# A change to a kernel

A Trainium2 kernel in raw Bass. Each change is traced through the code before it is run; then its result is given, and at the end why.

## The inputs

The reference program's inputs, by name, type and shape:

~~~text
x: float32 [32, 64, 128]
ctx_1024: float32 [32, 64, 128]
mask_1x1xSxS2_fk1: float32 [1, 1, 64, 64]
L0_attn_W_in: float32 [128, 2320]
L0_attn_conv_w: float32 [256, 4]
L0_attn_conv_b: float32 [256]
L0_attn_delta_param: float32 [16]
L0_attn_W_gate: float32 [128, 256]
L0_attn_norm_w: float32 [256]
L0_attn_W_out: float32 [256, 128]
L0_xattn_Wq: float32 [128, 128]
L0_xattn_bq: float32 [128]
L0_xattn_Wk: float32 [128, 128]
L0_xattn_bk: float32 [128]
L0_xattn_Wv: float32 [128, 128]
L0_xattn_bv: float32 [128]
L0_xattn_Wo: float32 [128, 128]
L0_xattn_bo: float32 [128]
L0_ffn_w_gate: float32 [16, 128]
L0_ffn_w1_e: float32 [16, 64, 128]
L0_ffn_w3_e: float32 [16, 64, 128]
L0_ffn_w2_e: float32 [16, 128, 64]
L0_ffn_w1_s: float32 [128, 128]
L0_ffn_w3_s: float32 [128, 128]
L0_ffn_w2_s: float32 [128, 128]
L1_attn_w_qkv: float32 [128, 384]
L1_attn_w_out: float32 [128, 128]
L1_attn_b_out: float32 [128]
L1_xattn_Wq: float32 [128, 128]
L1_xattn_Wkv: float32 [128, 256]
L1_xattn_Wout: float32 [128, 128]
L1_xattn_bout: float32 [128]
L1_ffn_proj_w: float32 [8, 128]
L1_ffn_proj_b: float32 [8]
L1_ffn_expert_bias: float32 [8]
L1_ffn_fc1_w: float32 [8, 256, 128]
L1_ffn_fc1_b: float32 [8, 256]
L1_ffn_fc2_w: float32 [8, 128, 256]
L1_ffn_fc2_b: float32 [8, 128]
L1_ffn_sh1_w: float32 [512, 128]
L1_ffn_sh1_b: float32 [512]
L1_ffn_sh2_w: float32 [128, 512]
L1_ffn_sh2_b: float32 [128]
~~~

## The kernel

This version passes the check below. Parts that the changes do not touch are left out, as marked.

~~~python
from contextlib import ExitStack
import concourse.bass as bass
from concourse import mybir
F32 = mybir.dt.float32
BF16 = mybir.dt.bfloat16
I32 = mybir.dt.int32
ALU = mybir.AluOpType
ACT = mybir.ActivationFunctionType
AX = mybir.AxisListType.X
P = 128
SEQ = 64
TOKENS = 2048
CHUNK = 512
NCH = TOKENS // CHUNK
TILES = CHUNK // P
# ... lines 16 to 20 left out
def build(nc, dram, out, where_c, where_w):
    with ExitStack() as ctx:
        _program(nc, ctx, dram, out, where_c, where_w)
def _program(nc, ctx, dram, out, where_c, where_w):
    def sb(name, shape, dt=F32):
        return ctx.enter_context(nc.sbuf_tensor("sb_" + name, shape, dt))
    def sem(name):
        return ctx.enter_context(nc.semaphore(name))
    bank = [ctx.enter_context(nc.psum_tensor(f"bank{k}", [P, 512], F32)) for k in range(8)]
# ... lines 30 to 36 stand in the diff
        return const_sb[:, a:a + n]
    def const_bf(name):
        return const(name).bitcast(BF16)
    def w(stage, name):
        a, n = where_w[stage][name]
        a -= 0 if stage else skip0
        return w_sb[stage][:, a:a + n]
    ident, centre, mean = const("ident"), const("centre"), const("mean")
    xs = sb("xs", [P, CHUNK])
# ... lines 46 to 49 left out
    s_x0 = sem("first_x_loaded")
# ... lines 51 to 62 left out
    s_xs = sem("x_copied")
    def wait(eng, s, value):
        if isinstance(value, int) and value <= 0:
            return
        eng.wait_ge(s, value + 1 if any(s is one_ahead for one_ahead in (s_x, s_lnv, s_cen, s_t1, s_zt)) else value)
    def settled(eng):
        eng.wait_ge(s_const, 16)
    def cols(c):
        return xT[:, bass.ts(c, CHUNK)] if isinstance(c, int) else xT[:, bass.ds(c * CHUNK, CHUNK)]
# ... lines 72 to 77 left out
    def norm_pe_var(pe, t):
        wait(pe, s_sq, t + 1)
        pe.matmul(bank[7][:], mean, sq[:], start=True, stop=True).then_inc(s_var, 1)
    def norm_act_square(act, t, centred=None):
        if centred is None:
            wait(act, s_resid, t + 1)
            act.activation(sq[:], resid[:], ACT.Square).then_inc(s_sq, 1)
        else:
            wait(act, s_cen, t + 1)
            act.activation(sq[:], centred, ACT.Square).then_inc(s_sq, 1)
    def norm_act_rstd(act, t, load=True):
# ... lines 89 to 91 left out
        act.activation(lnv[:], bank[7][:], ACT.Ln, bias=eps_ln[:]).then_inc(s_lnv, 1)
        wait(act, s_lnv, t + 1)
        wait(act, s_x, t)
        act.activation(rstd[:], lnv[:], ACT.Exp, scale=-0.5).then_inc(s_rstd, 1)
    def norm_dve_scale(dve, t, c, centred=None):
        wait(dve, s_rstd, t + 1)
        settled(dve)
        dve.tensor_tensor(cols(c), resid[:] if centred is None else centred, rstd[:], ALU.mult).then_inc(s_x, 1)
    def nothing(part):
# ... lines 101 to 104 left out
    def is_first(c):
        return isinstance(c, int) and c == 0
    def is_last(c):
        return isinstance(c, int) and c == NCH - 1
    def run(eng, fronts, pres, tails, opening):
        hook = nothing
        for front, pre, tail in zip(fronts, pres, tails):
            front(0, hook, lambda piece: pre(1, piece))
            with eng.Fori(1, NCH - 1) as c:
                front(c, lambda part: tail(c - 1, part), lambda piece: pre(c + 1, piece))
            front(NCH - 1, lambda part: tail(NCH - 2, part), opening if front is fronts[-1] else nothing)
            hook = lambda part, tail=tail: tail(NCH - 1, part)
        return hook
    after_prep = sb("centring", [P, 41])
    bcol, bcen, wmean = after_prep[:, 0:4], after_prep[:, 4:8], after_prep[:, 8:41]
# ... lines 120 to 122 left out
    to_centre = [(1, "wo", 0, 1), (2, "w2", 0, 9), (3, "wo", 0, 1), (4, "wo", 0, 1), (5, "s2", 0, 4), (5, "f2", 0, 8),
# ... lines 124 to 127 left out
    def fold_mean(n):
        at = sum(t[3] for t in to_centre[:n])
        return wmean[:, at:at + to_centre[n][3]]
    eps_ln = sb("eps_ln", [P, 1])
    eps_rms = sb("eps_rms", [P, 1])
# ... lines 133 to 136 left out
    def carve(start):
        at = [start]
        def take(n):
            at[0] += n
            assert at[0] <= 24624, at[0]
            return arena[:, at[0] - n:at[0]]
        return take
# ... lines 144 to 153 stand in the diff
    xcv = take(2 * SEQS * (SEQ + 3)).rearrange("p (m b t) -> p m b t", m=2, b=SEQS)
# ... lines 155 to 164 stand in the diff
    dtz = sb("dtz", [P, NH, NH])
    dta = sb("dta", [P, NH, NH])
# ... lines 167 to 178 stand in the diff
    s_zero = sem("zeros_set")
    s_v, s_vev = sem("v_ready"), sem("v_copied")
    s_xp, s_xcv = sem("x_projected"), sem("x_padded")
    s_cv, s_th, s_si = sem("taps_done"), sem("tanh_done"), sem("silu_done")
    s_gp, s_gt = sem("gate_projected"), sem("gate_tanh")
    s_tr, s_xbd = sem("x_transposed"), sem("x_by_batch")
    s_R, s_l, s_L = sem("decay_operand"), sem("decay_exponent"), sem("decay_exp")
    s_g, s_m, s_y = sem("g_ready"), sem("m_ready"), sem("y_ready")
    s_yg, s_ysq = sem("y_gated"), sem("y_squared")
    s_ss, s_po, s_rl, s_rms, s_t1 = (sem("y_square_sums"), sem("mixer_projected"), sem("rms_log"), sem("rms_ready"),
                                     sem("mixer_scaled"))
    def seqs(ap, b):
# ... lines 191 to 198 stand in the diff
    qg = take(4 * CHUNK).rearrange("p (g n) -> p g n", g=4)
# ... lines 200 to 206 left out
    qb, kb, bo1, mneg = sb("qb", [P, 4]), sb("kb", [P, 4]), sb("bo1", [P, 1]), sb("mneg", [P, SEQ])
# ... lines 208 to 216 left out
    take = carve(12000)
# ... lines 218 to 238 left out
    take = carve(0)
# ... lines 240 to 254 left out
                                                sem("window_inverse"), sem("window_weights"), sem("window_added"))
# ... lines 256 to 258 left out
    s_hs_read, s_wl, s_wb = sem("head_sums_read"), sem("window_log_sum"), sem("window_bounds")
    take = carve(6700)
# ... lines 261 to 263 left out
    take = carve(11840)
# ... lines 265 to 301 left out
    take = carve(0)
# ... lines 303 to 305 left out
    take = carve(6700)
# ... lines 307 to 352 left out
    SCALE_AT = {(2, 13): 0, (3, 5): 1, (3, 13): 2}
# ... lines 354 to 363 stand in the diff
        sync.dma_start(ctxT[:], dram["ctx"]).then_inc(s_ctx, 16)
        for n in range(1, STAGES):
            sync.dma_start(w_sb[n][:], dram[f"w{n}"]).then_inc(s_w[n], 16)
        for c in range(NCH):
            wait(sync, s_x, NCH * (STAGES - 1) + c + 1)
            done = NORM_ORDER[c]
            sync.dma_start(out[:, bass.ts(done, CHUNK)], xT[:, bass.ts(done, CHUNK)]).then_inc(s_out, 16)
        sync.wait_ge(s_out, 16 * NCH)
    @block.gpsimd
    def _(pool):
        def centre_weights():
            for n, (stage, name, first, many) in enumerate(to_centre):
                pool.wait_ge(s_wsum, n + 1)
                v, m = fold_tiles(stage, name, first, many), fold_mean(n)
                pool.tensor_scalar(m, m, -1.0 / 128, None, ALU.mult).then_inc(s_fold, 1)
# ... lines 379 to 385 stand in the diff
        def front0(c, hook, nxt):
            if not is_first(c):
                hook(0)
            for k in range(TILES):
                wait(pool, s_l, 8 * c + 2 * k - 2)
                a = la[:, 4 * c + k, :] if isinstance(c, int) else la[:, bass.ds(4 * c + k, 1), :].rearrange("p a h -> p (a h)")
                settled(pool)
                pool.tensor_tensor(decay[k % 2], a.unsqueeze(2).to_broadcast([P, NH, SEQ]),
                                   const("upto").unsqueeze(1).to_broadcast([P, NH, SEQ]), ALU.mult).then_inc(s_R, 1)
            if is_first(c):
                centre_weights()
        def tail0(c, part):
# ... lines 398 to 406 stand in the diff
                pool.wait_ge(s_y, TILES * NCH)
# ... lines 408 to 414 left out
        def pre3(c, piece):
            if piece == 4:
                wait(pool, s_wi, c + 1)
                pool.tensor_tensor(winv3, winv3, in_ab, ALU.mult).then_inc(s_wb, 1)
                wait(pool, s_wb, c + 1)
# ... lines 420 to 438 left out
        def stage4():
            pool.wait_ge(s_const, 16)
            for h in range(HALVES):
# ... lines 442 to 444 left out
                for j in range(4):
                    pool.tensor_tensor(qx4[:, half_rows(h), j, :], q,
                                       const("inner")[:, j:j + 1].unsqueeze(2).to_broadcast([P, 4, SEQ]), ALU.mult).then_inc(s_qx4, 1)
        setup_pool()
        run(pool, [front0, front1, front2, front3], [no_pre, no_pre, no_pre, pre3], [tail0, tail1, tail2, tail3], nothing)
        stage4()
    @block.scalar
    def _(act):
# ... lines 453 to 462 stand in the diff
            act.activation(la[:], bank[6][:, 0:256].rearrange("p (i h) -> p i h", i=NH), ACT.Abs).then_inc(s_dte, 1)
            act.wait_ge(s_dte, 2)
            act.activation(dtl[:], dta[:], ACT.Exp, scale=-1.0).then_inc(s_dte, 1)
# ... lines 466 to 493 stand in the diff
                wait(act, s_si, 2 * c)
                act.activation(th[:, m], xh[:, m], ACT.Tanh).then_inc(s_th, 1)
# ... lines 496 to 512 stand in the diff
                act.activation(Ls[u % 2].rearrange("p h t -> p (h t)"), bank[2 + u % 2][:], ACT.Exp).then_inc(s_L, 1)
# ... lines 514 to 526 stand in the diff
                norm_act_square(act, c, bank[6][:])
            if part == 2:
                norm_act_rstd(act, c, load=False)
        def pre1(c, piece):
            if piece == 0:
                wait(act, s_s, 8 * c)
                wait(act, s_kp, c + 1)
                for j in range(4):
                    act.activation(kx[:, :, j, :], bank[2][:].rearrange("p (b t) -> p b t", b=SEQS), ACT.Identity,
                                   scale=const("inner")[:, j:j + 1], bias=kb[:, j:j + 1]).then_inc(s_kx, 1)
            if piece == 1:
                wait(act, s_pv, 4 * c)
                for q, bk in enumerate((5, 0)):
                    wait(act, s_vp, 2 * c + q + 1)
                    for h2 in range(2):
                        for i in range(2):
                            r, o = slice(64 * h2, 64 * h2 + 64), 16 * i + 8 * h2
                            act.activation(vx[r, 4 * q:4 * q + 4, i, :, o:o + 8],
                                           bank[bk][r, :].rearrange("p (b g r) -> p b g r", b=4, g=4)[:, :, :, o:o + 8],
                                           ACT.Copy).then_inc(s_vx, 1)
        def front1(c, hook, nxt):
            if is_first(c):
                act.wait_ge(s_p1, 3)
                act.wait_ge(s_y, TILES * NCH)
# ... lines 551 to 554 left out
            def inverse(k):
                wait(act, s_pv, 4 * c + k + 1)
                wait(act, s_o, 4 * c + k - 1)
                act.activation(rden[k % 2], bank[1][:, P:2 * P], ACT.Ln).then_inc(s_dl, 1)
                wait(act, s_dl, 4 * c + k + 1)
                act.activation(rden[k % 2], rden[k % 2], ACT.Exp, scale=-1.0).then_inc(s_rd, 1)
            for i in range(8 + 2):
                if i >= 5 and i % 2 == 1:
                    inverse((i - 5) // 2)
                if i >= 2:
# ... lines 565 to 568 left out
                    act.activation(probT[k % 2][:, 2 * (u % 2):2 * (u % 2) + 2].rearrange("p g i n -> p (g i n)"),
                                   bank[0 if u % 2 else 5][:], ACT.Copy).then_inc(s_pt, 1)
# ... lines 571 to 587 left out
        def pre2(c, piece):
            if piece == 0:
                wait(act, s_lg, c + 1)
                wait(act, s_rc, R_OPS * c)
                act.activation(rt[:].rearrange("p k e -> p (k e)"), bank[4][:, 0:64], ACT.Tanh, scale=0.5).then_inc(s_rt, 1)
            if piece == 1:
                wait(act, s_ctp, c + 1)
                wait(act, s_cb, 8 * c)
                act.activation(combT[0:48, 0:CHUNK], bank[4][0:48, :].bitcast(BF16)[:, 0:CHUNK], ACT.Copy).then_inc(s_ct, 1)
# ... lines 597 to 626 left out
        def pre3(c, piece):
            if piece == 0:
                for n, dst in enumerate((lq, lk[:, :, 2:2 + SEQ])):
# ... lines 630 to 632 left out
                    act.activation(dst, src, ACT.Copy, scale=128.0 ** -0.5 if n == 0 else 1.0).then_inc(s_c3, 1)
# ... lines 634 to 648 left out
            if piece == 4:
                wait(act, s_ws, 2 * c + 2)
                wait(act, s_wn, c)
                act.activation(winv3, wden, ACT.Ln).then_inc(s_wl, 1)
# ... lines 653 to 678 left out
        def k_copy4(h):
            wait(act, s_k4, h + 1)
            wait(act, s_t4, 4 * (2 * h - 4))
            act.activation(k4[h % 3], bank[4][:].rearrange("p (b t) -> p b t", b=4), ACT.Copy).then_inc(s_kx4, 1)
# ... lines 683 to 688 left out
        def v_by_head4(h):
            wait(act, s_v4, h + 1)
            wait(act, s_pv4, 2 * h - 2)
            for j in range(4):
                act.activation(vx4[:, half_rows(h), j, :, 8 * j:8 * j + 8],
                               bank[4][:].rearrange("p (b g r) -> p b g r", b=4, g=4)[:, :, :, 8 * j:8 * j + 8],
                               ACT.Copy).then_inc(s_vx4, 1)
# ... lines 696 to 701 left out
        def maxima_copy4(k):
            wait(act, s_tm4, k + 1)
            wait(act, s_t4, 4 * k - 4)
            act.activation(maxT4[k % 2], turned4, ACT.Copy).then_inc(s_mt4, 1)
# ... lines 706 to 737 left out
        def shared5(c, hook):
# ... lines 739 to 742 left out
            for n in range(4):
                wait(act, s_sf1, 4 * c + n + 1)
                wait(act, s_sf2, 4 * c + n - 3)
                act.activation(act5[n], bank[n][:], ACT.Gelu, bias=w(5, "sb1")[:, n:n + 1]).then_inc(s_sge, 1)
                if c == 0 and n == 0:
# ... lines 748 to 751 left out
                    act.activation(sg5, zt, ACT.Tanh, scale=0.5).then_inc(s_th5, 1)
        def gelu_ahead5(m):
            wait(act, s_f1, m + 1)
            wait(act, s_fd, m - 7)
            act.activation(gelu_ahead[m % 8], up_bank(0, m)[:], ACT.Gelu, bias=w(5, "b1")[:, m % 16:m % 16 + 1]).then_inc(s_ge, 1)
        def out_ahead5(q):
            wait(act, s_fd, 2 * q + 2)
            act.activation(out5[q], bank[6 + q % 2][:], ACT.Copy).then_inc(s_eo, 1)
        def gelu_up5(c, i):
            wait(act, s_f1, 16 * c + i + 1)
            wait(act, s_h5, 16 * (c - AHEAD) + i - 3)
            act.activation(act5[i % 4], up_bank(c, i)[:], ACT.Gelu, bias=w(5, "b1")[:, i:i + 1]).then_inc(s_ge, 1)
# ... lines 764 to 799 left out
    def _(dve):
        def setup_dve():
            dve.memset(eps_ln[:], LN_EPS).then_inc(s_eps, 1)
            dve.memset(eps_rms[:], RMS_EPS).then_inc(s_eps, 1)
# ... lines 804 to 806 left out
            dve.wait_ge(s_const, 16)
# ... lines 808 to 817 stand in the diff
            dt = bank[6][:, 0:256].rearrange("p (i h) -> p i h", i=NH)
            dve.tensor_tensor(dtz[:], dt, w(0, "delta").unsqueeze(1).to_broadcast([P, NH, NH]), ALU.add).then_inc(s_dtc, 1)
# ... lines 820 to 822 left out
            dve.wait_ge(s_dtc, 3)
# ... lines 824 to 832 stand in the diff
            for i in range(8):
                m, k = i % 2, (3, 0, 1, 2)[i // 2]
                x = xcv[:, m, :, k:k + SEQ]
# ... lines 836 to 844 left out
            for m in range(2):
                wait(dve, s_th, 2 * c + m + 1)
                wait(dve, s_tr, 2 * c)
                dve.scalar_tensor_tensor(out=xa[:, m].rearrange("p k n -> p (k n)"),
# ... lines 849 to 862 stand in the diff
                wait(dve, s_L, 8 * c + u + 1)
                wait(dve, s_y, 4 * c + k - 1)
# ... lines 865 to 872 stand in the diff
                    dve.tensor_reduce(fold_mean(u), fold_tiles(stage, name, first, many), AX, ALU.add).then_inc(s_wsum, 1)
            if is_first(c):
                dve.wait_ge(s_bv, 1)
                dve.wait_ge(s_w[5], 16)
# ... lines 877 to 882 stand in the diff
                dve.tensor_copy(bcen, bank[7][:, 4:8]).then_inc(s_bcp, 1)
        def tail0(c, part):
            if part == 0:
# ... lines 886 to 888 left out
                dve.tensor_tensor(resid[:], bank[7][:], rms_r, ALU.mult).then_inc(s_t1, 1)
                wait(dve, s_t1, c + 1)
                settled(dve)
                dve.tensor_tensor(resid[:], resid[:], cols(c), ALU.add).then_inc(s_resid, 1)
            if part == 1:
                norm_dve_scale(dve, c, c, bank[6][:])
        def pre1(c, piece):
            if piece == 0:
# ... lines 897 to 899 left out
                dve.tensor_copy(cdup, ctx_c.rearrange("p (b t) -> p b t", b=SEQS).unsqueeze(2)
                                .to_broadcast([P, SEQS, 2, SEQ])).then_inc(s_cd, 1)
# ... lines 902 to 907 left out
        def front1(c, hook, nxt):
            if is_first(c):
# ... lines 910 to 912 left out
                dve.tensor_tensor(qb[:], const("group"), w(1, "bq").to_broadcast([P, 4]), ALU.mult).then_inc(s_p1, 1)
                dve.tensor_tensor(kb[:], const("inner"), w(1, "bk").to_broadcast([P, 4]), ALU.mult).then_inc(s_p1, 1)
                dve.tensor_scalar(mneg[:], w(1, "mask"), -1000000000.0, None, ALU.mult).then_inc(s_p1, 1)
                dve.wait_ge(s_p1, 3)
                dve.wait_ge(s_y, TILES * NCH)
# ... lines 918 to 920 left out
            def masked(u):
                wait(dve, s_s, 8 * c + u + 1)
                wait(dve, s_tp, 8 * c + u - 2)
                dve.tensor_tensor(prob[u % 3].rearrange("p (h t) -> p h t", h=8),
                                  bank[2 + u % 3][:].rearrange("p (h t) -> p h t", h=8),
                                  mneg[:].unsqueeze(1).to_broadcast([P, 8, SEQ]), ALU.add).then_inc(s_ms, 1)
# ... lines 927 to 929 left out
            def less_max(u):
                wait(dve, s_mx, 8 * c + u + 1)
                s = prob[u % 3].rearrange("p (h t) -> p h t", h=8)
                dve.tensor_tensor(s, s, rowmax[u % 3][:].unsqueeze(2).to_broadcast([P, 8, SEQ]), ALU.subtract).then_inc(s_sb, 1)
# ... lines 934 to 1470 left out
        stage5(stage4(run(dve, [front0, front1, front2, front3], [no_pre, pre1, pre2, pre3], [tail0, tail1, tail2, tail3], opening4)))
# ... lines 1472 to 1484 stand in the diff
            pe.wait_ge(s_w[0], 16)
            for i in range(NH):
                mm = pe.matmul(bank[6][:, i * NH:(i + 1) * NH], xT[:, i * P:(i + 1) * P], w(0, "w_dt"),
# ... lines 1488 to 1510 stand in the diff
            if is_first(c):
# ... lines 1512 to 1526 stand in the diff
            def l_g(k):
                wait(pe, s_R, 4 * c + k + 1)
                for half in range(2):
                    u = 2 * k + half
                    if k == 0:
                        wait(pe, s_gt, 2 * c + 1 + half)
                    else:
                        wait(pe, s_L, 8 * c + u - 1)
                    pe.matmul(bank[2 + half][:].rearrange("p (h t) -> p h t", h=8), ident_bf,
                              const_bf("acausal").unsqueeze(1).to_broadcast([P, 8, SEQ]), start=True, stop=False)
# ... lines 1537 to 1564 stand in the diff
                if k:
                    y(k - 1)
            if is_first(c):
                pe.wait_ge(s_fold, 2)
                pe.wait_ge(s_dtc, 4)
                pe.matmul(bank[7][:, 0:1], w(1, "wo"), w(1, "bv"), start=True, stop=True).then_inc(s_bv, 1)
            y(TILES - 1)
            if is_first(c):
                pe.wait_ge(s_bcol, 4)
# ... lines 1574 to 1590 stand in the diff
            if part == 2:
                norm_pe_var(pe, c)
        def pre1(c, piece):
            if piece == 0:
                ctx_c = ctxT[:, bass.ts(c, CHUNK)] if isinstance(c, int) else ctxT[:, bass.ds(c * CHUNK, CHUNK)]
                wait(pe, s_ms, 8 * c - 2)
                wait(pe, s_x, c + 1)
                pe.matmul(bank[4][:], w(1, "wq"), cols(c), start=True, stop=True).then_inc(s_qp, 1)
# ... lines 1599 to 1608 left out
        def front1(c, hook, nxt):
            if is_first(c):
                pe.wait_ge(s_yg, 2 * NCH)
                pe.wait_ge(s_L, 8 * NCH)
                pe.wait_ge(s_m, 8 * NCH)
# ... lines 1614 to 1672 left out
        def tail1(c, part):
            t = NCH + c
            if part == 0:
                wait(pe, s_o, 4 * c + 4)
                wait(pe, s_lnv, t)
                pe.matmul(bank[7][:], w(1, "wo"), attn, start=True, stop=True).then_inc(s_po1, 1)
            if part == 2:
# ... lines 1680 to 1686 stand in the diff
                mm.then_inc(s_lg, 1)
            if piece == 1:
# ... lines 1689 to 1691 left out
                for k in range(TILES):
# ... lines 1693 to 1695 left out
        def front2(c, hook, nxt):
            if is_first(c):
                pe.wait_ge(s_pt, 8 * NCH)
                pe.wait_ge(s_o, TILES * NCH)
# ... lines 1700 to 1703 left out
            for n in range(9 + 2):
                if n < 9:
# ... lines 1706 to 1711 left out
                    pe.matmul(bank[n % 2][:], w1v[:, i, :], cols(c), start=True, stop=True).then_inc(s_g2, 1)
# ... lines 1713 to 1716 left out
                    pe.matmul(bank[2 + n % 2][:], w3v[:, i, :], cols(c), start=True, stop=True).then_inc(s_u2, 1)
# ... lines 1718 to 1752 left out
        def pre3(c, piece):
            if piece == 0:
                wait(pe, s_hs_read, 2 * c)
                wait(pe, s_x, 2 * NCH + c + 1)
                for n in range(3):
                    if n == 2:
                        wait(pe, s_c3, 3 * c)
                    pe.matmul(bank[2 + n][:], w(3, "wqkv")[:, n * P:(n + 1) * P], cols(c), start=True, stop=True).then_inc(s_q3, 1)
# ... lines 1761 to 1815 left out
        def rows(g):
            return slice(32 * g, 32 * g + 32)
# ... lines 1818 to 1833 left out
        def scores4(k, half):
# ... lines 1835 to 1840 left out
            if k > 0:
                wait(pe, s_kx4, 5 * ((k - 1) // 2) + 1)
                wait(pe, s_qx4, 4 * ((k - 1) // 2) + 4)
                wait(pe, s_e4, 4 * (k - 1) - 2 + 2 * half)
# ... lines 1845 to 1961 left out
        def tail4(c, part):
            t = 4 * NCH + c
            if part == 0:
# ... lines 1965 to 1967 left out
                pe.matmul(bank[7][:], w(4, "wo"), attn4[c % 2], start=True, stop=True).then_inc(s_po4, 1)
            if part == 2:
# ... lines 1970 to 1976 stand in the diff
                mm.then_inc(s_lg5, 1)
# ... lines 1978 to 1980 left out
        def shared5(c, hook, it):
            for n in range(8):
                if n < 4:
                    wait(pe, s_sge, 4 * c + n - 3)
                    pe.matmul(bank[n][:], s1v[:, n, :], cols(c), start=True, stop=True).then_inc(s_sf1, 1)
# ... lines 1986 to 1994 left out
        def up_ahead5(m):
# ... lines 1996 to 1999 left out
            pe.matmul(up_bank(0, m)[:], f1v[:, m % 16, :], cols(m // 16), start=True, stop=True).then_inc(s_f1, 1)
# ... lines 2001 to 2046 left out
        def up5(c, i):
            wait(pe, s_ge, 16 * c + i - 3)
            pe.matmul(up_bank(c, i)[:], f1v[:, i, :], cols(c), start=True, stop=True).then_inc(s_f1, 1)
# ... lines 2050 to 2110 left out
def _layouts(np, a):
    B, S, D = a["x"].shape
    T = B * S
    f32 = np.float32
    def col(v):
        return np.ascontiguousarray(v).reshape(-1, 1)
    def rows(v):
        return np.broadcast_to(np.ascontiguousarray(v).reshape(1, -1), (128, v.size))
    def pad128(m):
        out = np.zeros((128, m.shape[1]), f32)
        out[:m.shape[0]] = m
        return out
    W_in = a["L0_attn_W_in"]
# ... lines 2124 to 2144 stand in the diff
              bq=col(a["L0_xattn_bq"]), bk=col(a["L0_xattn_bk"]), bv=col(a["L0_xattn_bv"]), bo=col(a["L0_xattn_bo"]),
              mask=np.concatenate([m, m], 0))
    def up(e, s):
        return np.concatenate([e.reshape(16 * 64, 128).T, s.T], 1)
    w2e = a["L0_ffn_w2_e"].transpose(0, 2, 1).reshape(8, 128, 128).transpose(1, 0, 2).reshape(128, -1)
    w3 = dict(wr=a["L0_ffn_w_gate"].T, w1=up(a["L0_ffn_w1_e"], a["L0_ffn_w1_s"]), w3=up(a["L0_ffn_w3_e"], a["L0_ffn_w3_s"]),
              w2=np.concatenate([w2e, a["L0_ffn_w2_s"].T], 1))
    w4 = dict(wqkv=a["L1_attn_w_qkv"], wo=a["L1_attn_w_out"], bo=col(a["L1_attn_b_out"]))
    w5 = dict(wq=a["L1_xattn_Wq"], wk=a["L1_xattn_Wkv"][:, :128], wv=a["L1_xattn_Wkv"][:, 128:], wo=a["L1_xattn_Wout"],
              bo=col(a["L1_xattn_bout"]))
    w6 = dict(wr=a["L1_ffn_proj_w"].T, br=rows(a["L1_ffn_proj_b"]), be=rows(a["L1_ffn_expert_bias"]),
# ... lines 2156 to 2159 left out
              s2=a["L1_ffn_sh2_w"].T.reshape(4, 128, 128).transpose(1, 0, 2).reshape(128, -1), sb2=col(a["L1_ffn_sh2_b"]))
    return {"x": a["x"].reshape(T, D).T, "ctx": a["ctx_1024"].reshape(T, D).T}, [w1, w2, w3, w4, w5, w6]
def _constants(np):
# ... lines 2163 to 2165 left out
    s, b = p % 64, p // 64
    out = {}
# ... lines 2168 to 2175 stand in the diff
    out["group"] = (c[:, None] // 32 == np.arange(4)[None, :]) / np.sqrt(8.0)
    out["inner"] = (c[:, None] // 8) % 4 == np.arange(4)[None, :]
    o64 = np.zeros((128, 2, 32))
# ... lines 2179 to 2182 left out
    o128 = np.zeros((128, 4, 32))
# ... lines 2184 to 2188 left out
    at = np.arange(64)[None, :]
# ... lines 2190 to 2194 left out
    for part in range(3):
# ... lines 2196 to 2199 left out
    for part in range(3):
# ... lines 2201 to 2220 left out
def _pack(np, parts):
    at, where = 0, {}
# ... lines 2223 to 2226 left out
def kernel(**inputs):
# ... lines 2228 to 2234 left out
    where_w = []
# ... lines 2236 to 2245 left out
~~~

## The check

Each version is built for the chip and then run in the instruction-level simulator with its race detector on. The run must end, and the outputs must be finite and agree with the reference within bounds. A version can fail by a data race, a semaphore race, a deadlock, NaN or inf, wrong values, a read of memory that it has not written, or a refusal by the build. The simulator fills memory that was never written with NaN and refuses most reads of bytes that still belong to an earlier tile.

## Change 1, to the kernel above

~~~diff
--- before.py
+++ after.py
@@ -30,7 +30,7 @@
     xT = sb("xT", [P, TOKENS])
     ctxT = sb("ctxT", [P, TOKENS])
     const_sb = sb("consts", [P, sum(n for _, n in where_c.values())])
-    skip0 = where_w[0]["wcT"][0] + where_w[0]["wcT"][1]
+    skip0 = where_w[0]["wC"][0] + where_w[0]["wC"][1]
     w_sb = [sb(f"w{n}", [P, sum(k for _, k in w.values()) - (0 if n else skip0)]) for n, w in enumerate(where_w)]
     def const(name):
         a, n = where_c[name]
@@ -144,10 +144,9 @@
     ident_bf = const_bf("ident_bf")
     NH, HD = 16, 16
     take = carve(0)
-    V = take(NH * CHUNK).rearrange("p (h n) -> p h n", h=NH)
-    wbT = V[:, 0:2, :].rearrange("p h n -> p (h n)")[:, 0:1024].rearrange("p (h n) -> p h n", n=P)
-    wcT = V[:, 2:4, :].rearrange("p h n -> p (h n)")[:, 0:1024].rearrange("p (h n) -> p h n", n=P)
-    KT = take(NH * P).rearrange("p (h n) -> p h n", h=NH)
+    BC = take(NH * CHUNK).rearrange("p (i n) -> p i n", i=NH)
+    bc_w = take(NH * P)
+    bc_w_tiles = bc_w.rearrange("p (i n) -> p i n", i=NH)
     decay = [take(NH * SEQ).rearrange("p (h t) -> p h t", h=NH) for _ in range(2)]
     Ls = [take(8 * SEQ).rearrange("p (h t) -> p h t", h=8) for _ in range(2)]
     Ms = [take(NH * SEQ).rearrange("p (h t) -> p h t", h=NH) for _ in range(2)]
@@ -155,10 +154,12 @@
     xh = take(2 * CHUNK).rearrange("p (m b t) -> p m b t", m=2, b=SEQS)
     th = take(2 * CHUNK).rearrange("p (m b t) -> p m b t", m=2, b=SEQS)
     xa = take(2 * CHUNK).rearrange("p (m k n) -> p m k n", m=2, k=TILES)
-    xbd = take(TILES * NH * 32).rearrange("p (k h b d) -> p k h b d", k=TILES, h=NH, b=2)
-    gt = take(TILES * 4 * SEQ).rearrange("p (k j t) -> p k j t", k=TILES, j=4)
-    yg = take(TILES * 4 * SEQ).rearrange("p (k j t) -> p k j t", k=TILES, j=4)
-    ysq = take(TILES * 4 * SEQ).rearrange("p (k j t) -> p k j t", k=TILES, j=4)
+    x_tok = take(TILES * NH * 32)
+    x_heads = x_tok.rearrange("p (k h e) -> p k h e", k=TILES, h=NH)
+    x_pairs = x_tok.rearrange("p (k g r e) -> p k g r e", k=TILES, g=NH // 2, r=2)
+    gt = take(2 * CHUNK).rearrange("p (b m k t) -> p b m k t", b=2, m=2, k=TILES)
+    yg = take(2 * CHUNK).rearrange("p (m k b t) -> p m k b t", m=2, k=TILES, b=2)
+    ysq = take(2 * CHUNK).rearrange("p (m k b t) -> p m k b t", m=2, k=TILES, b=2)
     rms_l = sb("rms_l", [P, CHUNK])[:]
     rms_r = sb("rms_r", [P, CHUNK])[:]
     la = sb("la", [P, NH, NH])
@@ -167,12 +168,9 @@
     dtl = sb("dtl", [P, NH, NH])
     cw = sb("cw", [P, 10])
     w0v = dict(w_x=w(0, "w_x").rearrange("p (m n) -> p m n", m=2),
-               w_gate=w(0, "w_gate").rearrange("p (b j n) -> p b j n", b=2, j=4),
-               w_out=w(0, "w_out").rearrange("p (b j n) -> p b j n", b=2, j=4))
-    rows_of = const("rows_of").rearrange("p (b n) -> p b n", b=2)
-    s_bc = sem("wb_wc_loaded")
-    s_kt = sem("head_products_ready")
-    s_ktc = sem("head_products_copied")
+               w_gate=w(0, "w_gate").rearrange("p (m n) -> p m n", m=2),
+               w_out=w(0, "w_out").rearrange("p (m n) -> p m n", m=2))
+    s_wb, s_wc = sem("wb_loaded"), sem("wc_loaded")
     s_dt = sem("dt_ready")
     s_dtc = sem("dt_chain")
     s_dte = sem("dt_softplus")
@@ -191,8 +189,7 @@
         return ap.rearrange("p (k b t) -> p k b t", k=TILES, b=2)[:, :, b, :]
     spare = sb("spare", [P, 8])
     s_zt = sem("logits_stored")
-    ysum2 = rms_r.rearrange("p (k j t) -> p k j t", k=TILES, j=2)
-    ysum1 = rms_l[:, 0:TILES * SEQ].rearrange("p (k t) -> p k t", k=TILES)
+    ysum = rms_r
     s_ys = sem("y_squares_added")
     take = carve(0)
     cdup = take(2 * CHUNK).rearrange("p (b i t) -> p b i t", b=SEQS, i=2)
@@ -354,10 +351,10 @@
     block = ctx.enter_context(nc.Block())
     @block.sync
     def _(sync):
-        for dst, name in ((wbT, "wbT"), (wcT, "wcT")):
+        sync.dma_start(xT[:, 0:CHUNK], dram["x"][:, 0:CHUNK]).then_inc(s_x0, 16)
+        for name, loaded in (("wB", s_wb), ("wC", s_wc)):
             a, n = where_w[0][name]
-            sync.dma_start(dst, dram["w0"][:, a:a + n].rearrange("p (h n) -> p h n", n=P)).then_inc(s_bc, 16)
-        sync.dma_start(xT[:, 0:CHUNK], dram["x"][:, 0:CHUNK]).then_inc(s_x0, 16)
+            sync.dma_start(bc_w[:, a:a + n], dram["w0"][:, a:a + n]).then_inc(loaded, 16)
         sync.dma_start(w_sb[0][:], dram["w0"][:, skip0:]).then_inc(s_w[0], 16)
         sync.dma_start(xT[:, CHUNK:], dram["x"][:, CHUNK:]).then_inc(s_x_in, 16)
         sync.dma_start(const_sb[:], dram["consts"]).then_inc(s_const, 16)
@@ -379,7 +376,7 @@
                 pool.wait_ge(s_fold, 2 * n + 1)
                 pool.tensor_tensor(v, v, m.unsqueeze(2).to_broadcast([P, many, P]), ALU.add).then_inc(s_fold, 1)
         def setup_pool():
-            pool.memset(xbd, 0.0).then_inc(s_zero, 1)
+            pool.memset(x_tok, 0.0).then_inc(s_zero, 1)
             pool.memset(xcv, 0.0).then_inc(s_zero, 1)
             pool.wait_ge(s_dtc, 4)
             pool.wait_ge(s_const, 16)
@@ -398,9 +395,7 @@
             if part == 0:
                 wait(pool, s_ysq, 2 * c + 2)
                 wait(pool, s_t1, c)
-                pool.tensor_tensor(ysum2, ysq[:, :, 0:2, :], ysq[:, :, 2:4, :], ALU.add).then_inc(s_ys, 1)
-                wait(pool, s_ys, 2 * c + 1)
-                pool.tensor_tensor(ysum1, ysum2[:, :, 0, :], ysum2[:, :, 1, :], ALU.add).then_inc(s_ys, 1)
+                pool.tensor_tensor(ysum.rearrange("p (k b t) -> p k b t", k=TILES, b=2), ysq[:, 0], ysq[:, 1], ALU.add).then_inc(s_ys, 1)
         def front1(c, hook, nxt):
             if is_first(c):
                 hook(0)
@@ -453,10 +448,6 @@
         def setup_act():
             load_set(act, EXP_LN_SET)
             act.wait_ge(s_eps, 2)
-            act.wait_ge(s_kt, NH)
-            for q in (0, 2, 1, 3):
-                h = q // 2 + 8 * (q % 2)
-                act.activation(KT[:, h:h + 7:2, :], bank[q][:].rearrange("p (h n) -> p h n", h=4), ACT.Copy).then_inc(s_ktc, 1)
         def dt_steps():
             act.wait_ge(s_dtc, 2)
             act.activation(dta[:], dtz[:], ACT.Abs).then_inc(s_dte, 1)
@@ -466,28 +457,26 @@
             act.wait_ge(s_dte, 3)
             act.activation(dtl[:], dtl[:], ACT.Ln, bias=one[:]).then_inc(s_dte, 1)
         def front0(c, hook, nxt):
-            def v_copy(h):
-                wait(act, s_v, 16 * c + h + 1)
-                act.activation(V[:, h, :], bank[h % 2][:], ACT.Copy).then_inc(s_vev, 1)
+            def bc_copy(n):
+                wait(act, s_v, 16 * c + n + 1)
+                act.activation(BC[:, n, :], bank[(4, 5, 0, 1)[n % 4]][:], ACT.Copy).then_inc(s_vev, 1)
             wait(act, s_g, 8 * c)
             if is_first(c):
-                act.wait_ge(s_kt, NH)
                 act.wait_ge(s_zero, 2)
-            for h in range(NH):
-                v_copy(h)
-                if is_first(c) and h == 6:
+            for n in range(NH):
+                bc_copy(n)
+                if is_first(c) and n == 6:
                     dt_steps()
-                if h == 4:
+                if n == 7:
                     hook(0)
-                if h == 7:
                     for m in range(2):
                         wait(act, s_xp, 2 * c + m + 1)
                         wait(act, s_cv, 8 * c)
                         act.activation(xcv[:, m, :, 3:], bank[2 + m][:].rearrange("p (b t) -> p b t", b=SEQS),
                                        ACT.Copy).then_inc(s_xcv, 1)
-                if h == 10:
+                if n == 11:
                     hook(1)
-                if h == 14:
+                if n == 15:
                     hook(2)
             for m in range(2):
                 wait(act, s_cv, 8 * c + 7 + m)
@@ -496,17 +485,16 @@
             for q in range(2):
                 wait(act, s_gp, 2 * c + q + 1)
                 wait(act, s_yg, 2 * c)
-                act.activation(gt[:, :, 2 * q:2 * q + 2, :].rearrange("p k j t -> p j k t"),
-                               bank[2 + q][:].rearrange("p (j k t) -> p j k t", j=2, k=TILES), ACT.Tanh,
+                act.activation(gt[:, :, q].rearrange("p b k t -> p k b t"),
+                               bank[2 + q][:].rearrange("p (k b t) -> p k b t", k=TILES, b=2), ACT.Tanh,
                                scale=0.5).then_inc(s_gt, 1)
             for m in range(2):
                 wait(act, s_tr, 2 * c + m + 1)
                 wait(act, s_y, 4 * c)
-                for b in range(2):
-                    r = slice(64 * b, 64 * b + 64)
-                    act.activation(xbd[r, :, 8 * m:8 * m + 8, b, :],
-                                   bank[4 + m][r, :].rearrange("p (k h d) -> p k h d", k=TILES, h=8), ACT.Copy,
-                                   scale=0.5).then_inc(s_xbd, 1)
+                for r in range(2):
+                    act.activation(x_pairs[:, :, 4 * m:4 * m + 4, r, 16 * r:16 * r + 16],
+                                   bank[4 + m][:].rearrange("p (k g r d) -> p k g r d", k=TILES, g=4, r=2)[:, :, :, r, :],
+                                   ACT.Copy, scale=0.5).then_inc(s_xbd, 1)
             for u in range(8):
                 wait(act, s_l, 8 * c + u + 1)
                 wait(act, s_m, 8 * c + u - 1)
@@ -514,13 +502,13 @@
             for q in range(2):
                 wait(act, s_yg, 2 * c + q + 1)
                 wait(act, s_ss, c)
-                act.activation(ysq[:, 2 * q:2 * q + 2], yg[:, 2 * q:2 * q + 2], ACT.Square).then_inc(s_ysq, 1)
+                act.activation(ysq[:, :, :, q, :], yg[:, :, :, q, :], ACT.Square).then_inc(s_ysq, 1)
         def tail0(c, part):
             if part == 0:
                 load_set(act, EXP_LN_SET)
                 wait(act, s_ss, c + 1)
                 wait(act, s_t1, c)
-                act.activation(rms_l, bank[6][:], ACT.Ln, scale=1.0 / 256, bias=eps_rms[:]).then_inc(s_rl, 1)
+                act.activation(rms_l, bank[6][:], ACT.Ln, scale=0.5, bias=eps_rms[:]).then_inc(s_rl, 1)
                 wait(act, s_rl, c + 1)
                 act.activation(rms_r, rms_l, ACT.Exp, scale=-0.5).then_inc(s_rms, 1)
             if part == 1:
@@ -808,10 +796,8 @@
             dve.wait_ge(s_w[0], 16)
             dve.tensor_scalar(cw[:, 0:8], w(0, "conv_w"), 0.5, None, ALU.mult)
             dve.tensor_scalar(cw[:, 8:10], w(0, "conv_b"), 0.5, None, ALU.mult)
-            for b in range(2):
-                for j in range(4):
-                    last = dve.tensor_scalar(w0v["w_out"][:, b, j, :], w0v["w_out"][:, b, j, :], w(0, "norm_w")[:, j:j + 1],
-                                             None, ALU.mult)
+            for m in range(2):
+                last = dve.tensor_scalar(w0v["w_out"][:, m, :], w0v["w_out"][:, m, :], w(0, "norm_w")[:, m:m + 1], None, ALU.mult)
             last.then_inc(s_prep, 1)
             dve.wait_ge(s_prep, 1)
             dve.wait_ge(s_dt, 1)
@@ -824,9 +810,7 @@
             dve.scalar_tensor_tensor(out=la[:], in0=la[:], scalar=-1.0, in1=dtz[:], op0=ALU.mult, op1=ALU.mult)\
                .then_inc(s_dtc, 1)
         def front0(c, hook, nxt):
-            wait(dve, s_g, 8 * c)
             settled(dve)
-            dve.tensor_copy(xs[:], cols(c)).then_inc(s_xs, 1)
             if is_first(c):
                 dve.wait_ge(s_zero, 2)
             hook(0)
@@ -849,14 +833,14 @@
                                          in0=th[:, m].rearrange("p b t -> p (b t)"), scalar=1.0,
                                          in1=xh[:, m].rearrange("p b t -> p (b t)"), op0=ALU.add, op1=ALU.mult)\
                    .then_inc(s_si, 1)
-            def gated(q):
-                wait(dve, s_y, 4 * c + 2 * q + 2)
+            def gated(b):
+                wait(dve, s_y, 4 * c + 4)
                 wait(dve, s_gt, 2 * c + 2)
                 wait(dve, s_po, c)
                 wait(dve, s_ysq, 2 * c)
-                dve.scalar_tensor_tensor(out=yg[:, 2 * q:2 * q + 2].rearrange("p k j t -> p (k j t)"),
-                                         in0=gt[:, 2 * q:2 * q + 2].rearrange("p k j t -> p (k j t)"), scalar=1.0,
-                                         in1=bank[q][:], op0=ALU.add, op1=ALU.mult).then_inc(s_yg, 1)
+                dve.scalar_tensor_tensor(out=yg[:, :, :, b, :], in0=gt[:, b], scalar=1.0,
+                                         in1=bank[b][:].rearrange("p (m k t) -> p m k t", m=2, k=TILES), op0=ALU.add,
+                                         op1=ALU.mult).then_inc(s_yg, 1)
             for u in range(8):
                 k, half = u // 2, u % 2
                 wait(dve, s_g, 8 * c + u + 1)
@@ -865,8 +849,6 @@
                 dve.tensor_tensor(Ms[k % 2][:, 8 * half:8 * half + 8, :],
                                   bank[4 + half][:].rearrange("p (h t) -> p h t", h=8), Ls[half], ALU.mult)\
                    .then_inc(s_m, 1)
-                if u == 6:
-                    gated(0)
                 if is_first(c):
                     stage, name, first, many = to_centre[u]
                     dve.wait_ge(s_w[stage], 16)
@@ -877,6 +859,7 @@
                 dve.tensor_tensor(bcol[:, 0:1], bank[7][:, 0:1], w(1, "bo"), ALU.add).then_inc(s_bcol, 1)
                 for n, b in enumerate((w(3, "bo"), w(4, "bo"), w(5, "sb2"))):
                     dve.tensor_copy(bcol[:, n + 1:n + 2], b).then_inc(s_bcol, 1)
+            gated(0)
             gated(1)
             if is_first(c):
                 dve.wait_ge(s_bcen, 1)
@@ -1472,13 +1455,6 @@
     @block.tensor
     def _(pe):
         def setup_pe():
-            pe.wait_ge(s_bc, 32)
-            for h in range(NH):
-                r = slice(64 * (h % 2), 64 * (h % 2) + 64)
-                i = h // 2
-                mm = pe.matmul(bank[2 * (h % 2) + i // 4][:, (i % 4) * P:(i % 4 + 1) * P], wcT[r, h // 2, :], wbT[r, h // 2, :],
-                               start=True, stop=True)
-                mm.then_inc(s_kt, 1)
             pe.wait_ge(s_x0, 16)
         def dt_products():
             pe.wait_ge(s_x_in, 16)
@@ -1488,23 +1464,25 @@
                                start=True, stop=True)
             mm.then_inc(s_dt, 1)
         def front0(c, hook, nxt):
-            for h in range(NH):
-                if is_first(c) and h in (0, 1, 2):
-                    pe.wait_ge(s_ktc, (1, 3, 4)[h])
-                if is_first(c) and h == 4:
+            for n in range(NH):
+                if is_first(c) and n % 8 == 0:
+                    pe.wait_ge((s_wb, s_wc)[n // 8], 16)
+                if is_first(c) and n == 4:
                     dt_products()
-                if h < 2:
-                    wait(pe, s_yg, 2 * c - 1 + h)
+                if n < 2:
+                    wait(pe, s_m, 8 * c)
+                elif n < 4:
+                    wait(pe, s_yg, 2 * c)
                 else:
-                    wait(pe, s_vev, 16 * c + h - 1)
-                pe.matmul(bank[h % 2][:], KT[:, h, :], cols(c), start=True, stop=True).then_inc(s_v, 1)
-                if h == 3:
+                    wait(pe, s_vev, 16 * c + n - 3)
+                pe.matmul(bank[(4, 5, 0, 1)[n % 4]][:], bc_w_tiles[:, n, :], cols(c), start=True, stop=True).then_inc(s_v, 1)
+                if n == 6:
                     hook(0)
-                if h == 9:
+                if n == 10:
                     hook(1)
-                if h == 13:
+                if n == 14:
                     hook(2)
-                if h == 5:
+                if n == 5:
                     wait(pe, s_L, 8 * c)
                     for m in range(2):
                         pe.matmul(bank[2 + m][:], w0v["w_x"][:, m, :], cols(c), start=True, stop=True).then_inc(s_xp, 1)
@@ -1512,15 +1490,11 @@
                 pe.wait_ge(s_const, 16)
                 pe.wait_ge(s_prep, 1)
             wait(pe, s_xcv, 2 * c + 2)
-            for j in range(4):
-                for b in range(2):
-                    mm = pe.matmul(bank[2 + j // 2][:, (j % 2) * 256:(j % 2) * 256 + 256], w0v["w_gate"][:, b, j, :],
-                                   seqs(cols(c), b), start=(b == 0), stop=(b == 1))
-                if j % 2:
-                    mm.then_inc(s_gp, 1)
+            for m in range(2):
+                pe.matmul(bank[2 + m][:], w0v["w_gate"][:, m, :], cols(c), start=True, stop=True).then_inc(s_gp, 1)
             for m in range(2):
                 wait(pe, s_si, 2 * c + m + 1)
-                wait(pe, s_m, 8 * c)
+                wait(pe, s_vev, 16 * c + 13 + m)
                 for k in range(TILES):
                     mm = pe.transpose(bank[4 + m][:, k * P:(k + 1) * P], xa[:, m, k, :], ident)
                 mm.then_inc(s_tr, 1)
@@ -1537,28 +1511,31 @@
                     pe.matmul(bank[2 + half][:], const("later"),
                               decay[k % 2][:, 8 * half:8 * half + 8, :].rearrange("p h t -> p (h t)"),
                               start=False, stop=True).then_inc(s_l, 1)
-                for half in range(2):
-                    u = 2 * k + half
-                    if k == 0:
-                        wait(pe, s_xbd, 4 * c + 4)
-                        wait(pe, s_vev, 16 * c + 16)
-                        wait(pe, s_xs, c + 1)
-                    else:
-                        wait(pe, s_m, 8 * c + u - 1)
-                    for b in range(2):
-                        q = (2 * k + b) * SEQ
-                        mm = pe.matmul(bank[4 + half][64 * b:64 * b + 64, :].rearrange("p (h t) -> p h t", h=8),
-                                       xs[:, q:q + SEQ], V[:, 8 * half:8 * half + 8, q:q + SEQ], start=True, stop=True)
-                    mm.then_inc(s_g, 1)
+                if k == 0:
+                    wait(pe, s_xbd, 4 * c + 4)
+                    wait(pe, s_vev, 16 * c + 16)
+                else:
+                    wait(pe, s_m, 8 * c + 2 * k)
+                for i in range(8):
+                    for half in range(2):
+                        r = slice(64 * half, 64 * half + 64)
+                        for b in range(2):
+                            q = (2 * k + b) * SEQ
+                            mm = pe.matmul(bank[4 + half][64 * b:64 * b + 64, i * SEQ:(i + 1) * SEQ], BC[r, i, q:q + SEQ],
+                                           BC[r, 8 + i, q:q + SEQ], start=True, stop=True)
+                mm.then_inc(s_g, 2)
             def y(k):
                 wait(pe, s_m, 8 * c + 2 * k + 2)
-                for j in range(4):
-                    for g in range(4):
-                        h = 4 * j + g
-                        q = (k % 2) * 256 + j * SEQ
-                        mm = pe.matmul(bank[k // 2][32 * g:32 * g + 32, q:q + SEQ],
-                                       xbd[:, k, h, :, :].rearrange("p b d -> p (b d)"), Ms[k % 2][:, h, :],
-                                       start=True, stop=True)
+                if k == 0:
+                    wait(pe, s_yg, 2 * c)
+                for m in range(2):
+                    for half in range(2):
+                        for g in range(4):
+                            for b in range(2):
+                                r = slice(64 * b, 64 * b + 64)
+                                at = (m * TILES + k) * SEQ
+                                mm = pe.matmul(bank[b][32 * g:32 * g + 32, at:at + SEQ], x_heads[r, k, 8 * m + 2 * g + half, :],
+                                               Ms[k % 2][r, 8 * half + 4 * m + g, :], start=(half == 0), stop=(half == 1))
                 mm.then_inc(s_y, 1)
             for k in range(TILES):
                 l_g(k)
@@ -1574,17 +1551,14 @@
                 pe.matmul(bank[7][:, 4:8], centre, bcol, start=True, stop=True).then_inc(s_bcen, 1)
         def tail0(c, part):
             if part == 0:
-                wait(pe, s_ys, 2 * c + 2)
+                wait(pe, s_ys, c + 1)
                 wait(pe, s_x, c)
-                for b in range(2):
-                    mm = pe.matmul(seqs(bank[6][:], b), rows_of[:, b, :], ysum1, start=True, stop=True)
-                mm.then_inc(s_ss, 1)
+                pe.matmul(bank[6][:], mean, ysum, start=True, stop=True).then_inc(s_ss, 1)
                 wait(pe, s_lnv, c)
                 wait(pe, s_bcp, 1)
-                for b in range(2):
-                    for j in range(4):
-                        mm = pe.matmul(seqs(bank[7][:], b), w0v["w_out"][:, b, j, :], yg[:, :, j, :],
-                                       start=(j == 0), stop=(j == 3))
+                for m in range(2):
+                    mm = pe.matmul(bank[7][:], w0v["w_out"][:, m, :], yg[:, m].rearrange("p k b t -> p (k b t)"),
+                                   start=(m == 0), stop=(m == 1))
                 mm.then_inc(s_po, 1)
             if part == 1:
                 norm_pe_centre(pe, c)
@@ -1680,7 +1654,7 @@
                 norm_pe_var(pe, t)
         def pre2(c, piece):
             if piece == 0:
-                wait(pe, s_xs, NCH + c + 1)
+                wait(pe, s_xs, c + 1)
                 wait(pe, s_ct, c)
                 for k in range(TILES):
                     mm = pe.matmul(bank[4][:, 16 * k:16 * k + 16], xs[:, k * P:(k + 1) * P], w(2, "wr"), start=True, stop=True)
@@ -1970,7 +1944,7 @@
                 norm_pe_var(pe, t)
             if part == 3:
                 pe.wait_ge(s_w[5], 16)
-                wait(pe, s_xs, 2 * NCH + c + 1)
+                wait(pe, s_xs, NCH + c + 1)
                 wait(pe, s_zt, c)
                 for k in range(TILES):
                     mm = pe.matmul(bank[7][:, HALF + 8 * k:HALF + 8 * k + 8], xs[:, k * P:(k + 1) * P], w(5, "wr"), start=True, stop=True)
@@ -2124,21 +2098,11 @@
     di, nh, ds, hd = 256, 16, 64, 16
     wB = W_in[:, di:di + nh * ds].reshape(D, nh, ds)
     wC = W_in[:, di + nh * ds:di + 2 * nh * ds].reshape(D, nh, ds)
-    wbT = wB.reshape(D, 8, 2, ds).transpose(2, 3, 1, 0).reshape(128, 8 * D)
-    wcT = wC.reshape(D, 8, 2, ds).transpose(2, 3, 1, 0).reshape(128, 8 * D)
-    wg = a["L0_attn_W_gate"].reshape(D, 4, 4, hd)
-    wgp = np.zeros((D, 2, 4, 4, 2, hd), f32)
-    wo = a["L0_attn_W_out"].reshape(4, 4, hd, D)
-    wop = np.zeros((4, 2, hd, 2, 4, D), f32)
-    nw = a["L0_attn_norm_w"].reshape(4, 4, hd)
-    nwp = np.zeros((4, 2, hd, 4), f32)
-    for b in range(2):
-        wgp[:, b, :, :, b, :] = wg
-        wop[:, b, :, b] = wo.transpose(1, 2, 0, 3)
-        nwp[:, b] = nw.transpose(1, 2, 0)
-    w1 = dict(wbT=wbT, wcT=wcT, w_x=W_in[:, :di], w_dt=W_in[:, di + 2 * nh * ds:],
-              delta=rows(a["L0_attn_delta_param"]), w_gate=wgp.reshape(D, -1), w_out=wop.reshape(128, -1),
-              norm_w=nwp.reshape(128, 4), conv_w=a["L0_attn_conv_w"].reshape(2, 128, 4).transpose(1, 0, 2).reshape(128, 8),
+    heads = [*range(0, nh, 2), *range(1, nh, 2)]
+    w1 = dict(wB=wB.reshape(D, -1), wC=wC.reshape(D, -1), w_x=W_in[:, :di], w_dt=W_in[:, di + 2 * nh * ds:][:, heads],
+              delta=rows(a["L0_attn_delta_param"][heads]), w_gate=a["L0_attn_W_gate"],
+              w_out=a["L0_attn_W_out"].reshape(2, 128, D).transpose(1, 0, 2).reshape(128, -1),
+              norm_w=a["L0_attn_norm_w"].reshape(2, 128).T, conv_w=a["L0_attn_conv_w"].reshape(2, 128, 4).transpose(1, 0, 2).reshape(128, 8),
               conv_b=a["L0_attn_conv_b"].reshape(2, 128).T)
     m = a["mask_1x1xSxS2_fk1"][0, 0]
     w2 = dict(wq=a["L0_xattn_Wq"].T, wk=a["L0_xattn_Wk"].T, wv=a["L0_xattn_Wv"].T, wo=a["L0_xattn_Wo"].T,
@@ -2168,8 +2132,6 @@
     out["ident"] = np.eye(128)
     out["centre"] = np.eye(128) - 1.0 / 128
     out["mean"] = np.full((128, 128), 1.0 / 128)
-    bp = (p // 16) % 2
-    out["rows_of"] = np.stack([np.broadcast_to((bp == k)[:, None], (128, 128)) for k in range(2)], 1)
     out["later"] = (b[:, None] == b[None, :]) & (s[:, None] > s[None, :])
     out["upto"] = s[:, None] <= np.arange(64)[None, :]
     out["acausal"] = np.where(np.arange(64)[None, :] < s[:, None], -30000.0, 0.0)
~~~

### Trace

1. Hunks in order.
- `skip0` ends at `wC`.
- Arena: `BC`, `bc_w`, `x_tok`, and `gt`/`yg`/`ysq` reshaped.
- `w0v` regrouped; `rows_of`, `s_bc`, `s_kt`, `s_ktc` dropped; `s_wb, s_wc` made; `ysum` = `rms_r`.
- Sync: x chunk 0 first, then `wB`/`wC` into `bc_w` on `s_wb`/`s_wc`.
- Pool: memset of `x_tok`; one `s_ys` per chunk.
- Act: `KT` copies gone; `bc_copy` over banks 4, 5, 0, 1; hooks moved; gate, `x_pairs`, `ysq` and Ln scale changed.
- DVE: `w_out` scale by `m`; `xs` copy and `s_g` wait gone; `gated` per `b`, after the u loop.
- PE: setup products gone; `BC` products, gate, G, y, tail rewritten; `s_xs` waits lowered by NCH.
- Host: heads permuted; `rows_of` constant gone.

2. Space. BC 8192, bc_w 10240, decay 12288, Ls 13312, Ms 15360, xcv 2·8·67=1072 gives 16432, xh 17456, th 18480, xa 19504, x_tok 21552, gt 22576, yg 23600, ysq 24624. The assertion allows `at[0] <= 24624`. In bytes that is 98496 per partition, exactly what the old carve took (V 8192, KT 2048, the rest equal). It fits, and yg/ysq keep their addresses for the last tail that runs in stage 1.

3. Head order. `BC[r, i]` with half holds head 2i+half, so G in bank 4+half slot i is head 2i+half, and Ms slot 8·half+i likewise. `heads` is even heads then odd, applied to `w_dt` and `delta`, so the decay slots match. In `y`, x head 8m+2g+half meets slot 8·half+4m+g, which is head 2(4m+g)+half: equal. Each x head fills `16 * r:16 * r + 16` of its 32 columns, so output partition is 16(2g+half)+d, the natural row of `w_out` reshaped (2,128). This closes.

4. PSUM bits in `y`. For one m, starts go to quadrants g=0..3 of banks 0 and 1, then half=1 accumulates in the same columns. Between start and stop of a group no other start hits that bank × quadrant. The Trainium skill's PSUM page puts the clear at bank × written quadrants, so nothing is lost; m=1 clears only finished groups. Row tile b writes bank b, and in G row tile half writes bank 4+half, so no bank gets two row tiles.

5. Bank reuse. n=0,1 (banks 4,5) wait `s_m` 8c; n=2,3 (banks 0,1) wait `s_yg` 2c; n=4 waits `s_vev` 16c+1, copy 0 done; n=15 waits 16c+12, copy 11 done. Transposes wait 16c+13 and 16c+14, covering copies 12 and 13. G at k=0 waits `s_xbd` 4c+4 and `s_vev` 16c+16; at k=2 it waits `s_m` 8c+4, the readings u=2,3. y(0) writes banks 0,1 after that full `s_vev` wait. Closed.

6. `mm.then_inc(s_g, 2)`: per chunk 4×2=8, matching `s_g` 8c+u+1 readers (u=7 needs 8c+8). Last matmul covers both banks since the Trainium skill's TensorE page has matmuls finish in program order. An increment of 2 on a compute instruction is unusual against the overview's "by 1"; a build refusal is possible but not shown.

7. Gate and RMS. gt[:, :, q] takes bank 2+q in (k b t); `gated(b)` reads gt[:, b] and bank b as (m k t), 512 each. The mean matrix gives sum/128, and scale 0.5 makes sum/256. `ysum` is overwritten by Exp only after `s_ss` c+1, so PE has read it. Pool waits `s_t1` for the previous reader.

8. Deadlock by moved hooks? PE hook(0) after n=6 needs `s_ys`, set by Pool's own hook(0) from last chunk's squares. Act hook(0) after copy 7 gives `s_rms`, DVE gives `s_resid`, PE hook(1) after n=10. Act hook(1) after copy 11 gives `s_sq`, PE hook(2) after n=14, Act hook(2) after copy 15. No cycle. In chunk 0, dt products at n=4 precede `dt_steps` after copy 6. PE issues bank-7 `s_bv` before y(3), and DVE now gates after that block; no cycle.

9. Removed DVE `s_g` wait and `xs` copy: G no longer reads `xs`, and the printed stage 2 and 5 waits drop by four counts, exactly the four removed increments.

10. New names. Does `s_wb` stay the DMA semaphore? The new line is `s_wb, s_wc = sem("wb_loaded"), sem("wc_loaded")`. Later in the same function `_program`, before the block, stands `s_hs_read, s_wl, s_wb = sem("head_sums_read"), sem("window_log_sum"), sem("window_bounds")`. It rebinds the local name. The engine bodies are closures run after it, so both `for name, loaded in (("wB", s_wb), ("wC", s_wc))` and `pe.wait_ge((s_wb, s_wc)[n // 8], 16)` use "window_bounds". The load itself remains ordered: DMA adds 16 and PE waits for 16.

11. Consequence in stage 3. Pool `pre3`, piece 4: `pool.tensor_tensor(winv3, winv3, in_ab, ALU.mult).then_inc(s_wb, 1)` then `wait(pool, s_wb, c + 1)`. `s_wb` is not in the one-ahead list, so the waits ask for 1, 2, 3, 4. The semaphore already holds 16 from the load; after the four increments it is 17, 18, 19, 20. Every wait passes at once, without the multiply having completed. That wait exists to order the write of `winv3` before what follows; the following line is left out, but a wait on its own engine's result right after it implies a dependent access. The GPSIMD page warns that consecutive Pool instructions do not order the cores; the simulator's detector would see an unordered write and access of `winv3`.

12. Semaphore race instead? The DMA increment is ordered before stage 3 through PE's wait of 16, the next increments come only from Pool much later, and PE's 16 can be met only by the DMA. So the semaphore values are well defined; what is lost is the data ordering. A complaint about mixed increments is the second possibility.

13. Weighing: layouts, banks, counts and space close. The rebound `s_wb` is certain on every schedule and strips the guard of `winv3` in the first stage 3 prelude. The forecast is a data race on that window buffer, with a semaphore complaint next and a refusal of the increment by 2 less likely.

Verdict before the run: it fails with a data race (chance of passing: 5 in 100).

### Result

The version failed with a data race.

~~~text
RaceCondition: Single-core race (core 0)
READ(sb_arena) without proper synchronization with prior op WRITE(sb_arena) which is Pool instruction #49, but this READ is only synchronized with Pool instructions through #46.
Prior Instruction I-230 :  PL TensorTensor wait:S[window_inverse]>=1 out=[dt.float32@sb_arena_set+6976:[[24624, 128], [1, 256]]] in=[dt.float32@sb_arena_set+6976:[[24624, 128], [1, 256]], dt.float32@sb_consts_set+2808:[[3320, 128], [1, 256]]] op=AluOpType.mult  update:S[window_bounds]++1
Current Instruction I-232 :  PL TensorTensor wait:S[window_bounds]>=1 out=[dt.float32@sb_arena_set+5440:[[24624, 128], [1, 1024]]] in=[dt.float32@sb_arena_set+5440:[[24624, 128], [1, 1024]], dt.float32@sb_arena_set+6976:[[24624, 128], [128, 2], [0, 4], [1, 128]]] op=AluOpType.mult  update:S[window_weights]++1
~~~

## Trying a fix

Steps 10 and 11 found it: I-230 writes `winv3` at 6976 and adds 1 to "window_bounds"; I-232 reads 6976 after `>=1`, already met by the load's 16. The two load semaphores need names of their own; `s_wc` is renamed as a precaution.

~~~diff
--- before.py
+++ after.py
@@ -171,5 +171,5 @@
                w_gate=w(0, "w_gate").rearrange("p (m n) -> p m n", m=2),
                w_out=w(0, "w_out").rearrange("p (m n) -> p m n", m=2))
-    s_wb, s_wc = sem("wb_loaded"), sem("wc_loaded")
+    s_wB_load, s_wC_load = sem("wb_loaded"), sem("wc_loaded")
     s_dt = sem("dt_ready")
     s_dtc = sem("dt_chain")
@@ -353,5 +353,5 @@
     def _(sync):
         sync.dma_start(xT[:, 0:CHUNK], dram["x"][:, 0:CHUNK]).then_inc(s_x0, 16)
-        for name, loaded in (("wB", s_wb), ("wC", s_wc)):
+        for name, loaded in (("wB", s_wB_load), ("wC", s_wC_load)):
             a, n = where_w[0][name]
             sync.dma_start(bc_w[:, a:a + n], dram["w0"][:, a:a + n]).then_inc(loaded, 16)
@@ -1467,5 +1467,5 @@
             for n in range(NH):
                 if is_first(c) and n % 8 == 0:
-                    pe.wait_ge((s_wb, s_wc)[n // 8], 16)
+                    pe.wait_ge((s_wB_load, s_wC_load)[n // 8], 16)
                 if is_first(c) and n == 4:
                     dt_products()
~~~

The loads now count on "wb_loaded" and "wc_loaded", so "window_bounds" starts at 0 and the wait for `c + 1` holds until the multiply of `winv3` has finished. No semaphore is added and no count or address moves. The remaining risk is a second fault that the race hid, such as wrong values from the new head order; the banks and layouts as traced speak against it. Chance of passing: 88 in 100.

The patched version passed the check.

The run confirms that the separate load semaphores remove the race and that no second fault lay behind it for this check; the patched version was not run on a chip. This cures the fault and gives up no overlap and no part of the change. The rename of `s_wc` was not tested alone. Renaming the later "window_bounds" variable and its uses in `pre3` would also do, if no left-out line uses that name.

## Why change 1 failed

The rule, from the code and the message, is that a wait orders an access only if it cannot be met without an increment that shows the producer complete. In the printed lines of the kernel before the change, the name `s_wb` went to the window semaphore alone, which stood at 0 before the first multiply of `winv3`.

Chip harm is unclear: the lost wait is real, but both operands span 128 partitions from the same start, so each core reads what it wrote. The Trainium skill's GPSIMD page warns of a read of partitions that a different core wrote.

The trace in hindsight. The forecast was right, and steps 10 and 11 decided it. Step 11 inferred the dependent access from a left-out line, and the second instruction of the message confirms it. The GPSIMD warning in that step concerns different cores, which these two operands do not show. Step 6 left open a refusal of `mm.then_inc(s_g, 2)`; the program was built and reached the window code, and the patched version keeps that line. Step 12's semaphore complaint did not come, since the message reports unsynchronized data. The layouts and banks of steps 2 to 5 also stand in the patched version.

To carry over. When a change adds a semaphore name in a long function whose engine bodies are closures, search the whole of that function for another assignment to the same name, then recompute every wait on it with the foreign increments included.
